# A change to a kernel

A Trainium2 kernel in raw Bass. Each change is traced through the code before it is run; then its result is given, and at the end why.

## The inputs

The reference program's inputs, by name, type and shape:

~~~text
x: float32 [2, 1024, 256]
ctx_1024: float32 [2, 154, 256]
mask_BxS2_bf1: bool [2, 154]
mask_Bx1xSxS2_if1: int32 [2, 1, 1024, 154]
L0_attn_W_DKV: float32 [256, 64]
L0_attn_W_UK: float32 [64, 256]
L0_attn_W_UV: float32 [64, 256]
L0_attn_W_UQ: float32 [256, 256]
L0_attn_W_O: float32 [256, 256]
L0_xattn_gm: float32 [256]
L0_xattn_bm: float32 [256]
L0_xattn_gl: float32 [256]
L0_xattn_bl: float32 [256]
L0_xattn_Wq: float32 [256, 1024]
L0_xattn_Wk: float32 [256, 1024]
L0_xattn_Wv: float32 [256, 1024]
L0_xattn_Wo: float32 [1024, 256]
L0_ffn_router_w: float32 [256, 8]
L0_ffn_router_b: float32 [8]
L0_ffn_expert_w: float32 [8, 256, 256]
L0_ffn_expert_b: float32 [8, 256]
L1_attn_Wqkv: float32 [768, 256]
L1_attn_bqkv: float32 [768]
L1_attn_Wproj: float32 [256, 256]
L1_attn_bproj: float32 [256]
L1_xattn_Wq: float32 [256, 256]
L1_xattn_bq: float32 [256]
L1_xattn_Wk: float32 [256, 256]
L1_xattn_bk: float32 [256]
L1_xattn_Wv: float32 [256, 256]
L1_xattn_bv: float32 [256]
L1_xattn_Wo: float32 [256, 256]
L1_xattn_bo: float32 [256]
L1_ffn_w_gate: int32 [768, 256]
L1_ffn_w_up: int32 [768, 256]
L1_ffn_w_down: int32 [256, 768]
L2_attn_in_proj_w: float32 [256, 1024]
L2_attn_conv_w: float32 [512, 4]
L2_attn_conv_b: float32 [512]
L2_attn_x_proj_w: float32 [512, 48]
L2_attn_dt_proj_w: float32 [16, 512]
L2_attn_dt_proj_b: float32 [512]
L2_attn_A_log: float32 [512, 16]
L2_attn_D: float32 [512]
L2_attn_out_proj_w: float32 [512, 256]
L2_attn_ln_g: float32 [256]
L2_attn_ln_b: float32 [256]
L2_attn_ff_w1: float32 [256, 1024]
L2_attn_ff_b1: float32 [1024]
L2_attn_ff_w2: float32 [1024, 256]
L2_attn_ff_b2: float32 [256]
L2_xattn_w_sim: float32 [768]
L2_xattn_b_sim: float32 [1]
L2_xattn_W_qv: float32 [1024, 256]
L2_xattn_b_qv: float32 [256]
L2_ffn_ln1_w: float32 [256]
L2_ffn_ln2_w: float32 [256]
L2_ffn_wq: float32 [256, 256]
L2_ffn_wk: float32 [256, 256]
L2_ffn_wv: float32 [256, 256]
L2_ffn_wo: float32 [256, 256]
L2_ffn_gate_w: float32 [8, 256]
L2_ffn_w1: float32 [8, 512, 256]
L2_ffn_w2: float32 [8, 256, 512]
L2_ffn_w3: float32 [8, 512, 256]
L3_attn_W_DQ: float32 [128, 16]
L3_attn_W_UQ: float32 [16, 128]
L3_attn_W_DKV: float32 [256, 16]
L3_attn_W_UKV: float32 [32, 256]
L3_attn_W_QR: float32 [64, 16]
L3_attn_W_KR: float32 [64, 16]
L3_attn_W_O: float32 [16, 16]
L3_attn_q_norm_w: float32 [16]
L3_attn_k_norm_w: float32 [16]
L3_xattn_Wq: float32 [256, 256]
L3_xattn_Wk: float32 [256, 256]
L3_xattn_Wv: float32 [256, 256]
L3_xattn_Wo: float32 [256, 256]
L3_xattn_bo: float32 [256]
L3_ffn_wq: float32 [256, 256]
L3_ffn_bq: float32 [256]
L3_ffn_wk: float32 [256, 256]
L3_ffn_bk: float32 [256]
L3_ffn_wv: float32 [256, 256]
L3_ffn_bv: float32 [256]
L3_ffn_wo: float32 [256, 256]
L3_ffn_bo: float32 [256]
L3_ffn_ln1_g: float32 [256]
L3_ffn_ln1_b: float32 [256]
L3_ffn_ln2_g: float32 [256]
L3_ffn_ln2_b: float32 [256]
L3_ffn_wr: float32 [256, 8]
L3_ffn_w1: float32 [8, 256, 1024]
L3_ffn_b1: float32 [8, 1024]
L3_ffn_w2: float32 [8, 1024, 256]
L3_ffn_b2: float32 [8, 256]
~~~

## The kernel

This version passes the check below. Parts that the changes do not touch are left out, as marked.

~~~python
from contextlib import ExitStack
import numpy as np
import concourse.bass as bass
from concourse import mybir
F32 = mybir.dt.float32
BF16 = mybir.dt.bfloat16
I32 = mybir.dt.int32
U8 = mybir.dt.uint8
F32R = mybir.dt.float32r
ALU = mybir.AluOpType
ACT = mybir.ActivationFunctionType
AX = mybir.AxisListType
NEG = -1e30
S = 1024
NT = 16
KC = 154
D = 256
QH = 96
QM = 98
LOW = 20500
# ... lines 21 to 25 left out
    def __init__(self, sem, unit=1):
        self.sem, self.unit, self.n, self.at = sem, unit, 0, {}
class Step:
    def __init__(self, inst):
        self.inst = inst
# ... lines 31 to 38 left out
    def __init__(self, real, own):
        self.real, self.own, self.past = real, own, {}
    def wait_ge(self, mark, key):
        if self.real is not None and self.past.get(id(mark), 0) < mark.at[key]:
            self.past[id(mark)] = mark.at[key]
            self.real.wait_ge(mark.sem, mark.at[key])
# ... lines 45 to 52 left out
    def matmul(self, *a, **k):
        return Step(self.real and self.real.matmul(*a, **k))
    def transpose(self, *a, **k):
        return Step(self.real and self.real.transpose(*a, **k))
    def activation(self, *a, **k):
        return Step(self.real and self.real.activation(*a, **k))
# ... lines 59 to 86 left out
class Heap:
    def __init__(self, view, lo, hi):
        self.view, self.lo, self.hi, self.at = view, lo, hi, lo
    def take(self, dims, dt=F32, p0=0, p1=128):
        n = int(np.prod(dims))
        off = self.at
        self.at += n if dt in (F32, I32, F32R) else (n + 1) // 2
        assert self.at <= self.hi, (self.at, self.hi)
        return self.view(off, dims, dt, p0, p1)
    def clear(self):
        self.at = self.lo
class Kernel:
# ... lines 99 to 103 left out
        with nc.sbuf_tensor("SC", [128, TOT - LOW], F32) as SC:
# ... lines 105 to 109 left out
        self.PS = ctx.enter_context(nc.psum_tensor("PS", [128, 8, 512], F32))
        self.split_scratch = False
        self.mm = Mark(ctx.enter_context(nc.semaphore("s_pe_results")))
        self.av = Mark(ctx.enter_context(nc.semaphore("s_act_results")))
        self.vv = Mark(ctx.enter_context(nc.semaphore("s_dve_results")))
# ... lines 115 to 118 left out
        self.WA = Heap(self.view, 10000, 16300)
        self.WB = [Heap(self.view, 16300, 18400), Heap(self.view, 18400, 20500)]
        self.scr = Heap(self.view, LOW, TOT)
        take = self.fixed.take
# ... lines 123 to 138 left out
    def view(self, off, dims, dt=F32, p0=0, p1=128):
# ... lines 140 to 171 left out
    def __init__(self, K, heap, name, dt=F32):
        self.n = K.ins[name].shape[1]
        self.at = heap.at
        self.to, self.src, self.ready = heap.take([self.n], dt), K.ins[name], K.load(f"d_{name}")
# ... lines 176 to 182 left out
class Norm(Stage):
    def __init__(self, K, tag, steps, mul=None, add=None, heap=None, weights=None):
        self.K, self.tag, self.steps, self.mul, self.add, self.weights = K, tag, steps, mul, add, weights
        self.src, self.xn = steps[0][1], steps[-1][2]
        heap = heap or K.scr
        at = heap.at
        self.st, self.sq, self.begin, self.lag = [], [], [], 0
        for kind, _, _, _ in steps:
            if kind == "ln":
                self.st.append((heap.take([NT, 6]), heap.take([NT, 2]), heap.take([NT]), heap.take([NT])))
                self.sq.append(None)
            else:
                self.st.append((None, heap.take([NT]), heap.take([NT]), heap.take([NT])))
                self.sq.append(heap.take([2, D]))
            self.begin.append(self.lag)
            self.lag += 1 if kind == "ln" else 2
        heap.at = at
        self.source = None
    def carried(self, host):
        host.next, self.source = self, host.sums
# ... lines 203 to 207 left out
    def root(self, e, r, g):
        vv, av, tag = self.K.vv, self.K.av, self.tag
        kind, src, _, eps = self.steps[r]
        st, mv, sd, rs = self.st[r]
        s_ = slice(4 * g, 4 * g + 4)
        if kind == "rms":
            e.wait_ge(av, (tag, r, "ms", 4 * g + 3))
            e.tensor_scalar(sd[:, s_], mv[:, s_], 1.0 / D, eps, ALU.mult, ALU.add).then_inc(vv, (tag, r, "var", g))
# ... lines 216 to 224 left out
    def scale(self, e, r, g):
        vv, tag = self.K.vv, self.tag
        kind, src, dst, _ = self.steps[r]
        st, mv, sd, rs = self.st[r]
        s_ = slice(4 * g, 4 * g + 4)
        e.wait_ge(self.K.av, (tag, r, "sd", g))
        e.reciprocal(rs[:, s_], sd[:, s_]).then_inc(vv, (tag, r, "rs", g))
        e.wait_ge(vv, (tag, r, "rs", g))
        for i in range(4 * g, 4 * g + 4):
            if kind == "ln":
                m = e.tensor_scalar(dst[:, i, :], src[:, i, :], mv[:, i, 0:1], rs[:, i:i + 1], ALU.subtract, ALU.mult)
            else:
                m = e.tensor_scalar(dst[:, i, :], src[:, i, :], rs[:, i:i + 1], None, ALU.mult)
            m.then_inc(vv, (tag, r, "xn", i))
    def tick_dve(self, e, t):
        for r, (kind, _, _, _) in enumerate(self.steps):
# ... lines 241 to 254 left out
        K, tag = self.K, self.tag
# ... lines 256 to 262 left out
        K, tag, sd = self.K, self.tag, self.st[r][2]
# ... lines 264 to 266 left out
        for r, (kind, _, _, _) in enumerate(self.steps):
# ... lines 268 to 274 left out
    def act_turned(self, e, k):
        K, tag = self.K, self.tag
        if self.weights is not None:
            e.wait_ge(self.weights.ready, "all")
        for c in range(2):
# ... lines 280 to 283 left out
            elif self.add is None:
                e.activation(dst, src, ACT.Copy, scale=self.mul(c)).then_inc(K.av, (tag, "T", k, c))
            else:
                e.activation(dst, src, ACT.Identity, scale=self.mul(c), bias=self.add(c)).then_inc(K.av, (tag, "T", k, c))
# ... lines 288 to 298 left out
    def pe_turn(self, e, k):
        K, tag = self.K, self.tag
        for c in range(2):
            for j in range(4):
                i = 4 * k + j
                e.wait_ge(K.vv, (tag, len(self.steps) - 1, "xn", i))
# ... lines 305 to 315 left out
    next = None
    def __init__(self, K, tag, O, wo, dst):
        self.K, self.tag, self.O, self.wo, self.dst = K, tag, O, wo, dst
        self.done = (K.mm, (tag, "o", 3, 1))
# ... lines 320 to 322 left out
        K, tag = self.K, self.tag
# ... lines 324 to 351 left out
        K, tag = self.K, self.tag
# ... lines 353 to 361 left out
        K, tag = self.K, self.tag
# ... lines 363 to 374 left out
class AddBias(Stage):
    def __init__(self, K, tag, dst, bias, ready=None):
        self.K, self.tag, self.dst, self.bias, self.ready = K, tag, dst, bias, ready
    def pool(self, e):
        if self.ready is not None:
            e.wait_ge(self.ready, "all")
        for k in range(4):
            v = self.dst[:, 4 * k:4 * k + 4, :]
            e.tensor_tensor(v, v, bc(self.bias.unsqueeze(1), [128, 4, D]), ALU.add).then_inc(self.K.gv, (self.tag, k))
class Meet(Stage):
    done = None
    def __init__(self, K, name):
        self.K, self.name = K, name
# ... lines 388 to 406 left out
    if K.tail is not None:
        norm.carried(K.tail)
        K.last.done = K.tail.done
    return norm
class Attention(Stage):
    has_post = False
    lead = 0.3
    def __init__(self, K, tag, KV, causal):
        self.K, self.tag, self.KV, self.causal = K, tag, KV, causal
        scr = K.scr
        self.qS = [scr.take([8, S], BF16) for _ in range(2)]
        kn = S if KV == S else 160
        self.kS = [scr.take([8, kn], BF16) for _ in range(2)]
        self.nk = (KV + 127) // 128
        self.vE = [scr.take([self.nk, 152]) for _ in range(2)]
        self.vh = [v[:, :, 0:136].rearrange("p t (h e) -> p t h e", e=17) for v in self.vE]
        self.P = [scr.take([4, 512]) for _ in range(2)]
        self.O = scr.take([NT, D])
        self.ST = [scr.take([2, 8, 104], BF16) for _ in range(3)]
        self.A = [scr.take([2, 8, 16]) for _ in range(3)]
        self.Oc = scr.take([512])
        self.Mst = [scr.take([4, 4, 32], BF16) for _ in range(2)]
        self.m2 = [scr.take([4, 4, 2]) for _ in range(2)]
        self.nm = scr.take([4, 4])
        self.ri = scr.take([4, 4, 1])
        self.mask = self.bias = None
        if KV == S:
# ... lines 434 to 443 left out
        self.steps = [(u, t) for u in range(len(self.units)) for t in range(self.tiles(u))]
# ... lines 445 to 462 left out
        for at, _, p in line:
            self.slots[max(0, int(at))].append(p)
        self.first = self.prep(0) + self.max_pieces(0) + [("fin1", 0), ("fin2", 0)]
# ... lines 466 to 497 left out
        K, tag = self.K, self.tag
# ... lines 499 to 512 left out
    def wait_segment_free(self, e, s):
        if s >= 2:
            e.wait_ge(self.K.mm, (self.tag, "pv", self.begin[4 * (s - 1)] // 2 - 1))
# ... lines 516 to 529 left out
        K = self.K
        b, hh = s // 2, s % 2
        t, rows, hq, hk = self.work[w]
# ... lines 533 to 541 left out
    def pe_piece(self, e, p):
        K, tag, PS = self.K, self.tag, self.K.PS
# ... lines 544 to 549 left out
        elif p[0] == "turn":
            _, s, w, z = p
            rows = self.work[w][1]
            ST = self.ST[self.number(s, w) % 3]
            pb = PS[:, self.bank(p), :].bitcast(BF16).rearrange("p (h n) -> p h n", h=8)
            e.wait_ge(K.gv, (tag, "parts", s, w))
# ... lines 556 to 560 left out
        elif p[0] == "max":
# ... lines 562 to 573 left out
            else:
                qt, jj = i // 2, i % 2
# ... lines 576 to 594 left out
        _, u, i, half = p
# ... lines 596 to 603 left out
    def pe_scores(self, e, n, jj):
        K, tag, PS = self.K, self.tag, self.K.PS
# ... lines 606 to 608 left out
        rows = min(128, self.KV - 128 * t)
        lo = self.first_query(u, t)
        diag = self.causal and t >= 4 * qb
        if n > 0:
            e.wait_ge(K.av, (tag, "exp", n - 1, jj))
# ... lines 614 to 624 left out
        m.then_inc(K.mm, (tag, "score", n, jj))
    def pe_values(self, e, n):
        K, tag = self.K, self.tag
        u, t = self.steps[n]
        s, g, qb = self.units[u]
        vE = self.vE[s % 2]
        lo = self.first_query(u, t)
        if t == 0 and u > 0:
            e.wait_ge(K.av, (tag, "Oc", u - 1))
        e.wait_ge(K.av, (tag, "exp", n, 1))
        for j in range(4):
            m = e.matmul(K.PS[32 * j:32 * j + 32, 4, lo:512], vE[:, t, 17 * (4 * g + j):17 * (4 * g + j) + 32], self.P[n % 2][:, j, lo:512],
                         start=t == 0, stop=t == self.tiles(u) - 1, tile_position=(0, 32 * j))
        m.then_inc(K.mm, (tag, "pv", n))
    def pe(self, e):
        e.wait_ge(self.K.gv, (self.tag, "filled"))
        for p in self.first:
            self.pe_piece(e, p)
        for n in range(len(self.steps)):
            for jj in range(2):
                self.pe_scores(e, n, jj)
                if jj == 1 and n > 0:
                    self.pe_values(e, n - 1)
                for p in self.slots[2 * n + jj]:
                    self.pe_piece(e, p)
        self.pe_values(e, len(self.steps) - 1)
        self.pe_piece(e, ("out", len(self.units) - 1))
    def act_piece(self, e, p):
        K, tag, PS = self.K, self.tag, self.K.PS
        if p[0] == "split":
            _, s, w = p
            b = s // 2
            t, rows, hq, hk = self.work[w]
            n = self.number(s, w)
            ps = PS[0:rows, self.bank(p), :]
            ST, a = self.ST[n % 3], self.A[n % 3]
            lo, hi = (0 if hq else 1), (2 if hk else 1)
            if self.bias is None:
# ... lines 663 to 667 left out
                if not self.has_post:
                    if n >= 3:
                        e.wait_ge(K.gv, (tag, "parts", *self.worked(n - 3)))
                    scale = {"scale": self.mask[2][:, 8 * b + t:8 * b + t + 1]} if self.mask is not None and hq else {}
                    e.activation(a[0:rows, lo:hi], ps[:, 128 * lo:128 * hi].rearrange("p (z h d) -> p z h d", h=8, d=16), ACT.Copy,
                                 **scale).then_inc(K.av, (tag, "aux", p))
# ... lines 674 to 702 left out
        _, s, w, z = p
        t, rows = self.work[w][0:2]
# ... lines 705 to 711 left out
    def act(self, e):
        K, tag, PS = self.K, self.tag, self.K.PS
        e.wait_ge(K.gv, (tag, "filled"))
        for p in self.first:
            self.act_piece(e, p)
        for n, (u, t) in enumerate(self.steps):
            rows = min(128, self.KV - 128 * t)
            lo = self.first_query(u, t)
            if n >= 2:
                e.wait_ge(K.mm, (tag, "pv", n - 2))
            for jj in range(2):
                e.wait_ge(K.mm, (tag, "score", n, jj))
                e.activation(self.P[n % 2][0:rows, 2 * jj:2 * jj + 2, lo:512], PS[0:rows, 2 * jj:2 * jj + 2, lo:512], ACT.Exp,
                             scale=0.25).then_inc(K.av, (tag, "exp", n, jj))
                if jj == 1 and t == 0 and u > 0:
                    self.act_sums(e, u - 1)
                for p in self.slots[2 * n + jj]:
                    self.act_piece(e, p)
        self.act_sums(e, len(self.units) - 1)
    def act_sums(self, e, u):
        K, tag = self.K, self.tag
        e.wait_ge(K.mm, (tag, "pv", self.begin[u + 1] // 2 - 1))
# ... lines 734 to 736 left out
    def parts(self, e, p, ps):
        K, tag = self.K, self.tag
        _, s, w = p
        t, rows, hq, hk = self.work[w]
        hh = s % 2
        a = self.A[self.number(s, w) % 3]
        lo, hi = (0 if hq else 1), (2 if hk else 1)
# ... lines 744 to 750 left out
    def dve_piece(self, e, p):
        K, tag, PS = self.K, self.tag, self.K.PS
        if p[0] == "split":
# ... lines 754 to 758 left out
            if self.bias is not None or self.has_post:
                if n >= 3:
                    e.wait_ge(K.gv, (tag, "parts", *self.worked(n - 3)))
# ... lines 762 to 818 left out
    def fill(self, e):
        K, tag = self.K, self.tag
        zero = self.vE + self.ST + self.Mst
        for k, v in enumerate(zero):
            e.memset(v, 0.0).then_inc(K.gv, (tag, "zero", k))
        full, part = self.KV // 128, self.KV % 128
        if part:
            for k, v in enumerate(self.P):
                e.memset(v, 0.0).then_inc(K.gv, (tag, "zero P", k))
        e.wait_ge(K.gv, (tag, "zero", len(zero) - 1))
# ... lines 829 to 834 left out
    def pool_piece(self, e, p):
        K, tag = self.K, self.tag
        if p[0] != "split":
            return
        _, s, w = p
        t, rows, hq, hk = self.work[w]
        n = self.number(s, w)
        ST, a = self.ST[n % 3], self.A[n % 3]
        lo, hi = (0 if hq else 1), (2 if hk else 1)
# ... lines 844 to 861 left out
        if hq:
            e.wait_ge(K.gv, (tag, "mid q", s, w))
            m = e.tensor_tensor(self.slot(ST, rows, 0, [5]), a[0:rows, 0], self.slot(ST, rows, 0, [3]), ALU.subtract)
            m.then_inc(K.gv, (tag, "lo q" if hk else "parts", s, w))
        if hk:
            e.wait_ge(K.gv, (tag, "mid k", s, w))
            e.tensor_tensor(self.slot(ST, rows, 1, [2]), a[0:rows, 1], self.slot(ST, rows, 1, [1]), ALU.subtract).then_inc(K.gv, (tag, "parts", s, w))
# ... lines 869 to 874 left out
class Fill(Stage):
    def __init__(self, att):
        self.att = att
    def pool(self, e):
        self.att.fill(e)
class Wait(Stage):
    def __init__(self, load, engines):
        self.load, self.engines = load, engines
    def pe(self, e):
        if "pe" in self.engines:
            e.wait_ge(self.load, "all")
    def act(self, e):
        if "act" in self.engines:
            e.wait_ge(self.load, "all")
    def dve(self, e):
        if "dve" in self.engines:
            e.wait_ge(self.load, "all")
    def pool(self, e):
        if "pool" in self.engines:
            e.wait_ge(self.load, "all")
    def sp(self, e):
        if "sp" in self.engines:
            e.wait_ge(self.load, "all")
# ... lines 898 to 903 left out
    def __init__(self, K):
        self.K = K
        self.c, self.x, self.t = K.load("d_const"), K.load("d_x"), K.load("d_ctx")
    def sp(self, e):
        K = self.K
# ... lines 909 to 914 left out
        K = self.K
# ... lines 916 to 945 left out
    def __init__(self, K, tag, dkv, ckv):
        self.K, self.tag, self.dkv, self.ckv = K, tag, dkv, ckv
    def pe(self, e):
        K = self.K
# ... lines 950 to 954 left out
        K = self.K
# ... lines 956 to 959 left out
        K = self.K
# ... lines 961 to 965 left out
    att = LatentAttention(K, "a0", S, True)
    att.views(w.to)
    att.ckv = K.scr.take([1024])
    K.tail = Project(K, "o0", att.O, rows_of(w.to[:, 1152:1664]), K.X)
# ... lines 970 to 972 left out
class Router:
    def __init__(self, K, tag):
        self.K, self.tag = K, tag
        take = K.scr.take
        self.l = take([NT, 8])
        self.mx, self.p, self.s, self.r = take([NT]), take([NT, 8]), take([NT]), take([NT])
    def pe_logits(self, e, wr, bias, norm=None):
        K = self.K
# ... lines 981 to 990 left out
        K = self.K
# ... lines 992 to 995 left out
        K, vv, tag = self.K, self.K.vv, self.tag
# ... lines 997 to 1006 left out
    def act_softmax(self, e):
        e.wait_ge(self.K.vv, (self.tag, "l-max"))
        e.activation(self.p, self.p, ACT.Exp).then_inc(self.K.av, (self.tag, "exp"))
# ... lines 1010 to 1022 left out
    next = None
    def __init__(self, K):
        self.K, self.w = K, K.W[2]
        self.done = (K.vv, ("2 sum", 4 * NT - 1, 1))
        w = self.w.to
        self.ew = w[:, 0:4096].rearrange("p (c e n) -> p c e n", c=2, e=8)
        self.rw = w[:, 4096:4112].rearrange("p (c n) -> p c n", c=2)
        self.rb = w[0:1, 4112:4120]
        self.eb = K.scr.take([D], F32, 0, 8)
        self.eb_ready = K.load("d_eb")
        self.router = Router(K, "r2")
        take = K.scr.take
        self.mx, self.sc, self.oh = take([NT]), take([NT, 8]), take([NT, 8])
        self.G = take([NT, 8])
        self.GT = take([2, 4, 128])
# ... lines 1038 to 1042 left out
        K, PS = self.K, self.K.PS
# ... lines 1044 to 1076 left out
        K = self.K
# ... lines 1078 to 1086 left out
        K, X, G, PS = self.K, self.K.X, self.G, self.K.PS
# ... lines 1088 to 1116 left out
    K.tail = st
    return [Norm(K, "n2", [layer(K.X, xn)]), Meet(K, "n2"), st]
class BatchAttention(Stage):
    def __init__(self, K):
        self.K, self.w = K, K.W[3]
        w = self.w.to
        self.wqkv = w[:, 0:1536].rearrange("p (c n) -> p c n", c=2)
        self.wo = rows_of(w[:, 1536:2048])
        take = K.scr.take
        self.rows = take([1024])
        self.rows_ready = K.load("d_pk3r")
        self.qk = [take([2, 768]) for _ in range(2)]
        self.pr = [take([2, 2, D]) for _ in range(2)]
        self.sc = [take([2, 2, 16]) for _ in range(2)]
        self.mx = [take([2, 16]) for _ in range(2)]
        self.ex = [take([2, 2, 16]) for _ in range(2)]
        self.O = take([NT, D])
# ... lines 1134 to 1136 left out
        K, PS = self.K, self.K.PS
# ... lines 1138 to 1149 left out
    def act(self, e):
        for i in range(8):
            e.wait_ge(self.K.vv, ("3 s-max", i))
            e.activation(self.ex[i % 2], self.sc[i % 2], ACT.Exp, scale=0.25).then_inc(self.K.av, ("3 exp", i))
    def dve(self, e):
        K, PS, vv = self.K, self.K.PS, self.K.vv
        e.wait_ge(self.rows_ready, "all")
        for i in range(8):
            x = i % 2
            qk, pr, sc, mx, ex = self.qk[x], self.pr[x], self.sc[x], self.mx[x], self.ex[x]
            if i >= 2:
                e.wait_ge(K.gv, ("3 pv", i - 2, 1))
# ... lines 1162 to 1183 left out
            for c in range(2):
                e.tensor_tensor(pr[:, 0, c].rearrange("p (h d) -> p h d", d=16), V[:, c].rearrange("p (h d) -> p h d", d=16),
                                bc(ex[:, 0, c].unsqueeze(2), [128, 16, 16]), ALU.mult).then_inc(vv, ("3 pv", i, c))
            e.wait_ge(vv, ("3 pv", i, 1))
            e.wait_ge(K.gv, ("3 pv", i, 1))
            for r in range(2):
                e.tensor_tensor(self.O[:, 8 * r + i, :], pr[:, r, 0], pr[:, r, 1], ALU.add).then_inc(vv, ("3 o", i, r))
    def pool(self, e):
        K = self.K
        for i in range(8):
# ... lines 1194 to 1196 left out
            for c in range(2):
                e.tensor_tensor(self.pr[x][:, 1, c].rearrange("p (h d) -> p h d", d=16), V[:, c].rearrange("p (h d) -> p h d", d=16),
                                bc(self.ex[x][:, 1, c].unsqueeze(2), [128, 16, 16]), ALU.mult).then_inc(K.gv, ("3 pv", i, c))
def stages_3(K):
    st = BatchAttention(K)
    norm = follow(K, Norm(K, "n3", [layer(K.X, st.O)]))
    K.tail = Project(K, "o3", st.O, st.wo, K.X)
    return [norm, Meet(K, "n3"), AddBias(K, "bias3", K.X, st.rows[:, 768:1024], st.rows_ready), st,
            Meet(K, "a3"), K.tail]
class Row(Stage):
    def __init__(self, K, name, n, heap=None):
        self.to, self.src, self.ready = (heap or K.scr).take([n]), K.ins[name], K.load(f"d_{name}")
    def sp(self, e):
        e.dma_start(self.to, self.src).then_inc(self.ready, "all")
def stages_4(K):
    w = K.W[4]
    row = Row(K, "pk4r", 1024)
    att = Attention(K, "a4", KC, False)
    att.wq = segments_of(w.to[:, 0:1536])
    att.bias = row.to[:, 0:768].rearrange("p (s n) -> p s n", s=2)
    norm = follow(K, Norm(K, "n4", [layer(K.X, K.view(LOW + 1024, [NT, D]))]))
    K.tail = Project(K, "o4", att.O, rows_of(w.to[:, 1536:2048]), K.X)
    K.early = Early()
    return [row, Fill(att), norm, Wait(w.ready, ("pe",)), Wait(row.ready, ("dve", "pool")), Meet(K, "n4"),
            att, AddBias(K, "bias4", K.X, row.to[:, 768:1024]), K.early, Meet(K, "a4"),
            K.tail]
class Early(Stage):
    def __init__(self):
        self.list = []
# ... lines 1226 to 1231 left out
class NormParts(Norm):
    def __init__(self, K, tag, src, xn):
        heap = K.scr
        self.hi, self.lo = heap.take([2, 2048], F32R), heap.take([2, 2048], F32R)
        super().__init__(K, tag, [layer(src, xn)])
    def act_turned(self, e, k):
        K, tag = self.K, self.tag
# ... lines 1239 to 1242 left out
        K, tag = self.K, self.tag
# ... lines 1244 to 1247 left out
                e.tensor_tensor(self.lo[:, c, s_], K.PS[:, 2 * k + c, :], self.hi[:, c, s_].bitcast(F32), ALU.subtract).then_inc(K.vv, (tag, "lo", k, c))
class Whole(Stage):
    def __init__(self, K, w):
        self.K, self.w, self.to = K, w, K.view(w.at, [w.n], F32R)
    def dve(self, e):
        e.wait_ge(self.w.ready, "all")
        for k in (0, 2):
            s_ = slice(1536 * k, 1536 * k + 1536)
            e.tensor_copy(self.to[:, s_], self.w.to[:, s_]).then_inc(self.K.vv, ("whole", k))
    def act(self, e):
        s_ = slice(1536, 3072)
        e.wait_ge(self.w.ready, "all")
        e.activation(self.to[:, s_], self.w.to[:, s_], ACT.Copy).then_inc(self.K.av, ("whole", 1))
class Swiglu(Stage):
    unit = 1.0 / 127.0
    next = None
    def __init__(self, K, tag, nf, norm, h, wg, wu, wd):
        self.K, self.tag, self.nf, self.norm, self.wg, self.wu, self.wd = K, tag, nf, norm, wg, wu, wd
        take = K.scr.take
        self.done = (K.mm, (tag, "down", 3, 1))
        self.h = h
        self.sg = [take([512]) for _ in range(2)]
        self.full = [take([512]) for _ in range(2)]
# ... lines 1271 to 1273 left out
        K, tag, PS, nf, x = self.K, self.tag, self.K.PS, self.nf, self.norm
# ... lines 1275 to 1311 left out
    def act(self, e):
        K, tag, nf = self.K, self.tag, self.nf
# ... lines 1314 to 1319 left out
        for n in range(4 * nf):
# ... lines 1321 to 1324 left out
            e.activation(self.sg[y], K.PS[:, 2 * (n % nf % 2), :], ACT.Silu, scale=self.unit).then_inc(K.av, (tag, "silu", n))
# ... lines 1326 to 1330 left out
    def dve(self, e):
        K, tag, X, nf = self.K, self.tag, self.K.X, self.nf
        def summed(k):
            for i2 in range(2):
                v = X[:, 4 * k + 2 * i2:4 * k + 2 * i2 + 2, :]
                e.wait_ge(K.mm, (tag, "down", k, i2))
                e.scalar_tensor_tensor(out=v, in0=K.PS[:, 4 + (2 * k + i2) % 4, :].rearrange("p (k c) -> p k c", k=2), scalar=self.unit, in1=v,
                                       op0=ALU.mult, op1=ALU.add).then_inc(K.vv, (tag, "sum", k, i2))
# ... lines 1339 to 1341 left out
            e.tensor_tensor(self.h[k % 2][1][:, f, :], self.full[n % 2], self.h[k % 2][0][:, f, :].bitcast(F32), ALU.subtract).then_inc(K.vv, (tag, "lo", k, f))
        for n in range(4 * nf):
            k, f = divmod(n, nf)
            e.wait_ge(K.mm, (tag, "up", n, 1))
            e.wait_ge(K.av, (tag, "silu", n))
            if n >= 2:
                e.wait_ge(K.vv, (tag, "lo", *divmod(n - 2, nf)))
            e.scalar_tensor_tensor(out=self.full[n % 2], in0=K.PS[:, 2 * (f % 2) + 1, :], scalar=self.unit, in1=self.sg[n % 2],
                                   op0=ALU.mult, op1=ALU.mult).then_inc(K.vv, (tag, "h", n))
            if n > 0:
                low(n - 1)
            if k > 0 and f == 3:
                summed(k - 1)
                if self.next is not None:
                    self.next.root(e, 0, k - 1)
        low(4 * nf - 1)
        if self.next is not None:
            for k in range(3):
                self.next.scale(e, 0, k)
        summed(3)
        if self.next is not None:
            self.next.root(e, 0, 3)
            self.next.scale(e, 0, 3)
def stages_5(K):
    w = K.W[5]
    whole = Whole(K, w)
    wg = whole.to[:, 0:1536].rearrange("p (c n) -> p c n", c=2)
    wu = whole.to[:, 1536:3072].rearrange("p (c n) -> p c n", c=2)
    wd = whole.to[:, 3072:4608].rearrange("p (f n) -> p f n", f=6)
    take = K.scr.take
    h = [[take([6, 512], F32R) for _ in range(2)] for _ in range(2)]
    norm = NormParts(K, "n5", K.X, K.view(K.scr.at + 8352, [NT, D]))
    take([160 + NT * D])
# ... lines 1375 to 1378 left out
    K.tail = Swiglu(K, "ffn5", 6, norm, h, lambda f, c: wg[:, c, 128 * f:128 * f + 128], lambda f, c: wu[:, c, 128 * f:128 * f + 128], lambda f: wd[:, f, :])
    return [whole, norm, K.tail]
class CrossNorm(Stage):
    def __init__(self, K, big):
        self.K, self.big = K, big
        self.ct = K.view(big.ct_at, [4, D])
        take = K.scr.take
        self.mk, self.mk8 = take([308]), take([308 // 4 + 1])
        self.st, self.mv, self.sd, self.rs = take([4, 6]), take([4, 2]), take([4]), take([4])
        self.ready = K.load("d_ctx1")
    def act(self, e):
        K, g = self.K, self.big
# ... lines 1391 to 1400 left out
    def dve(self, e):
        K, g, ct = self.K, self.big, self.ct
# ... lines 1403 to 1413 left out
        for b in range(2):
            for r in (32, 96):
                e.tensor_copy(g.aK[b][r:r + 1, S:S + KC], self.mk[0:1, KC * b:KC * b + KC]).then_inc(K.vv, ("1 mask row", b, r))
# ... lines 1417 to 1422 left out
        K = self.K
# ... lines 1424 to 1429 left out
class BigRows(Stage):
    def __init__(self, K, big, ctx):
        self.K, self.big = K, big
        self.ct, self.mk8, self.ready = ctx.ct, ctx.mk8, ctx.ready
    def sp(self, e):
        K, ctx = self.K, self.K.ins["ctx"]
        e.wait_ge(K.gv, "1 zero ct")
# ... lines 1437 to 1440 left out
    def pool(self, e):
        K, g = self.K, self.big
        e.memset(self.ct, 0.0).then_inc(K.gv, "1 zero ct")
        for b in range(2):
            e.memset(g.aK[b], 0.0).then_inc(K.gv, ("1 zero aK", b))
        e.memset(g.mQ, 0.0).then_inc(K.gv, "1 zero mQ")
        e.memset(g.Mst, 0.0).then_inc(K.gv, "1 zero Mst")
        for y in range(2):
            e.memset(g.vE[y][:, 9], 0.0).then_inc(K.gv, ("1 zero vE", y))
        e.wait_ge(K.gv, ("1 zero vE", 1))
# ... lines 1451 to 1460 left out
class BigCross(Stage):
    stretches = ((0, 0), (1, 0), (1, 1), (1, 2), (0, 1))
    pairs = 16
    rows = [128] * 9 + [26]
    context = ((0, 1, 2), (3, 4, 5), (6, 7))
    def __init__(self, K):
        self.K = K
# ... lines 1468 to 1474 left out
        self.hi, self.lo = ([], []), ([], [])
# ... lines 1476 to 1480 left out
        take = K.scr.take
# ... lines 1482 to 1486 left out
        self.P = [take([2, 512]) for _ in range(4)]
        self.vE = [take([10, 128]) for _ in range(2)]
# ... lines 1489 to 1499 left out
        self.first = [("proj", 0, i) for i in range(5)] + [("v", 0, 0)] + [("proj", 1, i) for i in range(5)] + [("v", 0, 1), ("v", 0, 2)]
# ... lines 1501 to 1528 left out
        self.banks, self.before = {}, {}
# ... lines 1530 to 1563 left out
        K = self.K
# ... lines 1565 to 1580 left out
        K, PS = self.K, self.K.PS
# ... lines 1582 to 1624 left out
        K, PS = self.K, self.K.PS
        _, pr, i = p
# ... lines 1627 to 1644 left out
        K, PS = self.K, self.K.PS
# ... lines 1646 to 1655 left out
    def pe_values(self, e, pr, d):
        K = self.K
        for z in range(2):
            t = 2 * (d % 5) + z
            e.wait_ge(K.av, ("1 exp", pr, d, z))
            if t == 0:
                e.wait_ge(K.av, ("v", pr, 2, "all"))
                if (pr, d) != (0, 0):
                    e.wait_ge(K.av, ("1 Oc", *self.half_before(pr, d // 5)))
            for j in range(2):
                m = e.matmul(K.PS[64 * j:64 * j + 64, 4, :], self.vE[pr % 2][:, t, 64 * j:64 * j + 64], self.P[self.buffer(pr, d, z)][:, j, :], start=t == 0,
                             stop=t == 9, tile_position=(0, 64 * j))
        m.then_inc(K.mm, ("1 pv", pr, d))
# ... lines 1669 to 1694 left out
    def act_piece(self, e, p):
# ... lines 1696 to 1704 left out
        elif p[0] == "v":
# ... lines 1706 to 1708 left out
            vE = self.vE[pr % 2].rearrange("p t d -> p (t d)")
# ... lines 1710 to 1789 left out
    def dve_add(self, e, pr, d):
# ... lines 1791 to 1796 left out
        P = self.P[self.buffer(pr, d, 1)]
# ... lines 1798 to 1843 left out
    def pool(self, e):
        K = self.K
        for pr, d in self.turns():
# ... lines 1847 to 1850 left out
            P = self.P[self.buffer(pr, d, 0)]
# ... lines 1852 to 1871 left out
class Mamba(Stage):
    passes = 4
    def __init__(self, K):
# ... lines 1875 to 1877 left out
        parts = []
# ... lines 1879 to 2464 left out
    def __init__(self, K, tag, nf, w1, w2, b1):
        self.done = (K.mm, (tag, "down", 3, 1))
        self.K, self.tag, self.nf, self.w1, self.w2, self.b1 = K, tag, nf, w1, w2, b1
        self.hT = [K.scr.take([nf, 512]) for _ in range(2)]
# ... lines 2469 to 2522 left out
def stages_6(K):
    w, wb = K.W[6]
    at = K.scr.at
    first = follow(K, Norm(K, "n6", [layer(K.X, K.view(LOW + 27000, [NT, D]))], heap=Heap(K.view, LOW + 31100, LOW + 31400)))
# ... lines 2527 to 2533 left out
    every_ = ("pe", "act", "dve", "pool")
# ... lines 2535 to 2693 left out
    def __init__(self, K, fused):
        self.K, self.f = K, fused
# ... lines 2696 to 2709 left out
    def __init__(self, K, fused):
        self.K, self.f = K, fused
        self.done = (K.mm, ("7 o", 7))
# ... lines 2713 to 2745 left out
def stages_7(K):
    f = Fused(K)
    every_ = ("pe", "act", "dve", "pool")
# ... lines 2749 to 2753 left out
    def __init__(self, K, tag, ohs):
        self.K, self.tag, self.ohs = K, tag, ohs
        take = K.scr.take
        self.loc = [take([8, NT]) for _ in range(2)]
        self.tot = [take([8, NT + 1]) for _ in range(2)]
        self.of = [take([8, NT + 1]) for _ in range(2)]
        self.on = take([NT + 1])
        self.count = self.of[1][:, :, NT]
# ... lines 2762 to 2794 left out
    def __init__(self, K, tag, tiles, bank, room, there, back):
        self.K, self.tag, self.n, self.bank, self.there, self.back = K, tag, tiles, bank, there, back
        take = K.scr.take
        self.iota, self.edge, self.code = take([128]), take([tiles]), take([2])
        self.a, self.b, self.whole = take([2, NT]), take([2, NT]), take([NT], I32)
        self.f, self.out_of, self.row = take([2 * tiles]), take([tiles]), take([tiles], I32)
        self.ob = [room.take([NT, 128], BF16) for _ in range(2)]
        self.oa = [room.take([NT, 2 * tiles], BF16) for _ in range(2)]
        self.eq = take([NT, tiles])
        self.stored = K.load(f"d_rows{tag}")
        self.home = [K.load(f"d_home{tag}_{k}") for k in range(8)]
# ... lines 2806 to 2892 left out
class Zero(Stage):
    def __init__(self, K, slots, zt):
        self.K, self.slots, self.zt, self.zeroed = K, slots, zt, K.load(f"d_zero{slots.tag}")
    def pool(self, e):
        e.memset(self.zt, 0.0).then_inc(self.K.gv, (self.slots.tag, "zt"))
    def sp(self, e):
        e.wait_ge(self.K.gv, (self.slots.tag, "zt"))
        self.slots.sp_zero(e, self.zt, self.zeroed)
class TopTwo(Stage):
# ... lines 2902 to 2938 left out
    def pool(self, e):
# ... lines 2940 to 2951 left out
        for k in range(2):
            e.memset(self.XE[k], 0.0).then_inc(K.gv, ("8 zero XE", k))
# ... lines 2954 to 2957 left out
        e.wait_ge(K.gv, ("8 zero XE", 1))
        e.wait_ge(K.vv, ("s8", "row"))
# ... lines 2960 to 3021 left out
    def act(self, e):
        K, PS = self.K, self.K.PS
        e.wait_ge(K.vv, "8 m2-m1")
        e.activation(self.g2[:, 1, :], self.g2[:, 1, :], ACT.Exp).then_inc(K.av, "8 gate exp")
# ... lines 3026 to 3042 left out
    def dve(self, e):
# ... lines 3044 to 3066 left out
        e.tensor_scalar(self.wif, self.wif, 7.0, 128.0, ALU.min, ALU.mult).then_inc(vv, "8 row")
        e.wait_ge(vv, "8 row")
# ... lines 3069 to 3109 left out
                turned(j + 1)
        self.slots.dve_home(e, self.yz, self.g2, self.next)
def stages_8(K):
    w = K.W[8]
    K.WA.clear()
    H = K.WA.take([NT, D])
    l1, l2 = w.to[:, 2048:2050], w.to[:, 2050:2052]
    att = Attention(K, "a8", S, False)
    att.wq = segments_of(w.to[:, 0:1536])
    every_ = ("pe", "act", "dve", "pool")
    first = follow(K, Norm(K, "n8", [layer(K.X, H), rms(H, att.O, 1e-5)], mul=lambda c: l1[:, c:c + 1], weights=w))
    out = [Wait(w.ready, every_), Fill(att), first, Meet(K, "n8"), att, Meet(K, "a8")]
    project = Project(K, "o8", att.O, rows_of(w.to[:, 1536:2048]), H)
    K.scr.clear()
    yz = K.scr.take([NT, 2, D])
    xn = K.view(LOW, [NT, D])
    norm = Norm(K, "n8b", [rms(H, xn, 1e-5)], mul=lambda c: l2[:, c:c + 1])
    norm.carried(project)
    moe = TopTwo(K, H, norm, yz, Heap(K.view, LOW + NT * D, LOW + 2 * NT * D))
# ... lines 3129 to 3132 left out
class ShortAttention(Attention):
# ... lines 3134 to 3144 left out
    def parts(self, e, p, ps):
# ... lines 3146 to 3156 left out
class Ranks(Stage):
    def __init__(self, K, att):
        self.K, self.att = K, att
        self.sq = [att.P[0][:, x, :].rearrange("p (s n) -> p s n", s=2) for x in range(2)]
        self.sd = att.P[1].rearrange("p a b -> p (a b)")[:, 0:NT * 32]
# ... lines 3162 to 3186 left out
    def dve(self, e):
# ... lines 3188 to 3201 left out
        e.reciprocal(rq, self.sd).then_inc(vv, "9 root")
class ShortOut(Stage):
    next = None
    def __init__(self, K, att):
        self.K, self.att = K, att
        self.done = (K.mm, ("9 o", 7))
# ... lines 3208 to 3245 left out
                self.next.tick_dve(e, k)
def stages_9(K):
    w = K.W[9]
    K.WA.clear()
    sm = K.WA.take([80])
    BD = K.WA.take([5, 8, 16])
    RQ = K.WA.take([NT, 2, 16])
    att = ShortAttention(K, "a9", S, True)
    att.views(w.to)
    att.sm, att.BD, att.RQ, att.flat = sm, BD, RQ, BD.rearrange("p z h d -> p (z h d)")
    every_ = ("pe", "act", "dve", "pool")
    norm = follow(K, Norm(K, "n9", [layer(K.X, att.O)]))
    K.tail = ShortOut(K, att)
    return [Wait(w.ready, every_), Fill(att), norm, Meet(K, "n9"), Ranks(K, att), Meet(K, "ranks"), att, Meet(K, "a9"),
            K.tail]
class MaskLoads(Stage):
    def __init__(self, K, b1, row):
        self.K, self.b1, self.row = K, b1, row
        self.ready = K.load("d_p10")
    def sp(self, e):
        K = self.K
        e.dma_start(self.row, K.ins["pk10r"]).then_inc(self.ready, "row")
# ... lines 3268 to 3271 left out
class Masks(Stage):
    def __init__(self, K, b1, an, mq, mT):
        self.K, self.b1, self.an, self.mq, self.mT = K, b1, an, mq, mT
    def dve(self, e):
# ... lines 3276 to 3282 left out
        e.tensor_tensor(self.mq, b1, bc(self.an.unsqueeze(2), [128, NT, KC]), ALU.mult).then_inc(vv, "10 mq")
# ... lines 3284 to 3302 left out
def stages_10(K):
    w = K.W[10]
    take = K.scr.take
    b1, an = take([NT, KC]), take([NT])
    mq, mT = take([NT, KC], BF16), take([2, 2048], BF16)
    row = take([256])
    loads = MaskLoads(K, b1, row)
    at = K.scr.at
    att = Attention(K, "a10", KC, False)
    norm = follow(K, Norm(K, "n10", [layer(K.X, K.view(at, [NT, D]))]))
    K.tail = Project(K, "o10", att.O, rows_of(w.to[:, 1536:2048]), K.X)
    att.wq = segments_of(w.to[:, 0:1536])
    att.mask = (mq, mT, an)
    every_ = ("pe", "act", "dve", "pool")
    return [loads, Fill(att), norm, Wait(w.ready, every_), Wait(loads.ready, every_), Meet(K, "n10"),
            Masks(K, b1, an, mq, mT), Meet(K, "masks"), att, AddBias(K, "bias10", K.X, row), Meet(K, "a10"),
            K.tail]
class Capacity(Stage):
    def __init__(self, K, H, norm, slots, yz, ring, zeroed):
        self.K, self.H, self.norm, self.xn, self.slots, self.yz, self.ring, self.zeroed = K, H, norm, norm.xn, slots, yz, ring, zeroed
# ... lines 3323 to 3364 left out
    def pool(self, e):
# ... lines 3366 to 3375 left out
        for k in range(2):
            e.memset(self.XE[k], 0.0).then_inc(K.gv, ("11 zero XE", k))
        e.wait_ge(self.zeroed, "all")
        e.wait_ge(sl.stored, "all")
        e.wait_ge(K.gv, ("11 zero XE", 1))
        e.wait_ge(K.vv, ("s11", "row"))
# ... lines 3382 to 3443 left out
    def dve(self, e):
# ... lines 3445 to 3456 left out
        for z, oh in enumerate((self.oh1, self.oh2)):
# ... lines 3458 to 3462 left out
            e.scalar_tensor_tensor(out=loc, in0=e512, scalar=512.0, in1=loc, op0=ALU.mult, op1=ALU.add).then_inc(vv, ("11 row", z))
            e.wait_ge(vv, ("11 row", z))
# ... lines 3465 to 3504 left out
        def summed(x):
            b2 = self.ring[x % 2][:, 4104:4360]
            e.wait_ge(self.w2_ready[x % 2], x)
            for i2 in range(2):
                if x >= 2:
                    e.wait_ge(self.y_gone[x % 2], x - 2)
                e.wait_ge(K.mm, ("11 down", x, i2))
                e.tensor_tensor(self.Y[x % 2][:, 2 * i2:2 * i2 + 2, :], PS[:, 4 + i2, :].rearrange("p (k c) -> p k c", k=2),
                                bc(b2.unsqueeze(1), [128, 2, D]), ALU.add).then_inc(vv, ("11 Y", x, i2))
# ... lines 3514 to 3529 left out
    def __init__(self, moe):
        self.moe = moe
# ... lines 3532 to 3534 left out
            self.moe.load_w2(e, x)
def stages_11(K):
    w = K.W[11]
    K.WA.clear()
    H = K.WA.take([NT, D])
    lw = w.to[:, 2048:2056].rearrange("p (z c) -> p z c", z=4)
    zt = K.WA.take([1024])
    row = Row(K, "pk11r", 1024, K.WA)
    att = Attention(K, "a11", S, False)
    att.wq = segments_of(w.to[:, 0:1536])
    att.bias = row.to[:, 0:768].rearrange("p (s n) -> p s n", s=2)
    every_ = ("pe", "act", "dve", "pool")
    att_at = K.scr.at
    K.scr.clear()
    ring = [K.scr.take([4360]) for _ in range(2)]
    yz = K.scr.take([NT, 2, D])
    xn = K.view(LOW + 8720, [NT, D])
    slots = Slots(K, "s11", 32, 5, Heap(K.view, LOW + 8720 + NT * D, LOW + 8720 + 2 * NT * D), K.xg, K.yg)
    zero = Zero(K, slots, zt)
    norm = Norm(K, "n11b", [layer(H, xn)], mul=lambda c: lw[:, 2, c:c + 1], add=lambda c: lw[:, 3, c:c + 1])
    moe = Capacity(K, H, norm, slots, yz, ring, zero.zeroed)
    moe_at, K.scr.at = K.scr.at, att_at
    first = follow(K, Norm(K, "n11", [layer(K.X, H), layer(H, K.view(LOW, [NT, D]))], mul=lambda c: lw[:, 0, c:c + 1],
                           add=lambda c: lw[:, 1, c:c + 1], heap=Heap(K.view, LOW + 32000, LOW + 32700), weights=w))
    project = Project(K, "o11", att.O, rows_of(w.to[:, 1536:2048]), H)
    norm.carried(project)
    meet = Meet(K, "o11")
    meet.done = project.done
    out = [row, zero, Fill(att), Wait(w.ready, every_), Wait(row.ready, every_), first, Meet(K, "n11"), att, AddBias(K, "bias11", H, row.to[:, 768:1024]), Meet(K, "a11"),
           project, meet]
    K.scr.at = moe_at
    return out + [FirstExperts(moe), norm, moe]
class End(Stage):
    def __init__(self, K):
        self.K, self.ready, self.early = K, K.load("d_out"), False
# ... lines 3570 to 3580 left out
def weights(K, q, own):
# ... lines 3582 to 3606 left out
    heap = K.WB[0] if q in (3, 8, 10) else K.WB[1]
# ... lines 3608 to 3770 left out
~~~

## The check

Each version is built for the chip and then run in the instruction-level simulator with its race detector on. The run must end, and the outputs must be finite and agree with the reference within bounds. A version can fail by a data race, a semaphore race, a deadlock, NaN or inf, wrong values, a read of memory that it has not written, or a refusal by the build. The simulator fills memory that was never written with NaN and refuses most reads of bytes that still belong to an earlier tile.

## Change 1, to the kernel above

~~~diff
--- before.py
+++ after.py
@@ -411,7 +411,7 @@
 class Attention(Stage):
     has_post = False
     lead = 0.3
-    def __init__(self, K, tag, KV, causal):
+    def __init__(self, K, tag, KV, causal, third=None, parts=None):
         self.K, self.tag, self.KV, self.causal = K, tag, KV, causal
         scr = K.scr
         self.qS = [scr.take([8, S], BF16) for _ in range(2)]
@@ -421,9 +421,12 @@
         self.vE = [scr.take([self.nk, 152]) for _ in range(2)]
         self.vh = [v[:, :, 0:136].rearrange("p t (h e) -> p t h e", e=17) for v in self.vE]
         self.P = [scr.take([4, 512]) for _ in range(2)]
+        if third is not None:
+            self.P.append(third.take([4, 512]))
+        self.pair = len(self.P) - 1
         self.O = scr.take([NT, D])
         self.ST = [scr.take([2, 8, 104], BF16) for _ in range(3)]
-        self.A = [scr.take([2, 8, 16]) for _ in range(3)]
+        self.A = [(parts or scr).take([2, 8, 16]) for _ in range(3)]
         self.Oc = scr.take([512])
         self.Mst = [scr.take([4, 4, 32], BF16) for _ in range(2)]
         self.m2 = [scr.take([4, 4, 2]) for _ in range(2)]
@@ -633,7 +636,7 @@
             e.wait_ge(K.av, (tag, "Oc", u - 1))
         e.wait_ge(K.av, (tag, "exp", n, 1))
         for j in range(4):
-            m = e.matmul(K.PS[32 * j:32 * j + 32, 4, lo:512], vE[:, t, 17 * (4 * g + j):17 * (4 * g + j) + 32], self.P[n % 2][:, j, lo:512],
+            m = e.matmul(K.PS[32 * j:32 * j + 32, 4, lo:512], vE[:, t, 17 * (4 * g + j):17 * (4 * g + j) + 32], self.P[n % len(self.P)][:, j, lo:512],
                          start=t == 0, stop=t == self.tiles(u) - 1, tile_position=(0, 32 * j))
         m.then_inc(K.mm, (tag, "pv", n))
     def pe(self, e):
@@ -643,11 +646,13 @@
         for n in range(len(self.steps)):
             for jj in range(2):
                 self.pe_scores(e, n, jj)
-                if jj == 1 and n > 0:
-                    self.pe_values(e, n - 1)
+                if jj == 1 and n > 0 and n % self.pair == 0:
+                    for m in range(n - self.pair, n):
+                        self.pe_values(e, m)
                 for p in self.slots[2 * n + jj]:
                     self.pe_piece(e, p)
-        self.pe_values(e, len(self.steps) - 1)
+        for m in range(len(self.steps) - self.pair, len(self.steps)):
+            self.pe_values(e, m)
         self.pe_piece(e, ("out", len(self.units) - 1))
     def act_piece(self, e, p):
         K, tag, PS = self.K, self.tag, self.K.PS
@@ -717,11 +722,11 @@
         for n, (u, t) in enumerate(self.steps):
             rows = min(128, self.KV - 128 * t)
             lo = self.first_query(u, t)
-            if n >= 2:
-                e.wait_ge(K.mm, (tag, "pv", n - 2))
+            if n >= len(self.P):
+                e.wait_ge(K.mm, (tag, "pv", n - len(self.P)))
             for jj in range(2):
                 e.wait_ge(K.mm, (tag, "score", n, jj))
-                e.activation(self.P[n % 2][0:rows, 2 * jj:2 * jj + 2, lo:512], PS[0:rows, 2 * jj:2 * jj + 2, lo:512], ACT.Exp,
+                e.activation(self.P[n % len(self.P)][0:rows, 2 * jj:2 * jj + 2, lo:512], PS[0:rows, 2 * jj:2 * jj + 2, lo:512], ACT.Exp,
                              scale=0.25).then_inc(K.av, (tag, "exp", n, jj))
                 if jj == 1 and t == 0 and u > 0:
                     self.act_sums(e, u - 1)
@@ -1211,7 +1216,7 @@
 def stages_4(K):
     w = K.W[4]
     row = Row(K, "pk4r", 1024)
-    att = Attention(K, "a4", KC, False)
+    att = Attention(K, "a4", KC, False, K.scr)
     att.wq = segments_of(w.to[:, 0:1536])
     att.bias = row.to[:, 0:768].rearrange("p (s n) -> p s n", s=2)
     norm = follow(K, Norm(K, "n4", [layer(K.X, K.view(LOW + 1024, [NT, D]))]))
@@ -3114,7 +3119,7 @@
     K.WA.clear()
     H = K.WA.take([NT, D])
     l1, l2 = w.to[:, 2048:2050], w.to[:, 2050:2052]
-    att = Attention(K, "a8", S, False)
+    att = Attention(K, "a8", S, False, K.WA)
     att.wq = segments_of(w.to[:, 0:1536])
     every_ = ("pe", "act", "dve", "pool")
     first = follow(K, Norm(K, "n8", [layer(K.X, H), rms(H, att.O, 1e-5)], mul=lambda c: l1[:, c:c + 1], weights=w))
@@ -3250,7 +3255,7 @@
     sm = K.WA.take([80])
     BD = K.WA.take([5, 8, 16])
     RQ = K.WA.take([NT, 2, 16])
-    att = ShortAttention(K, "a9", S, True)
+    att = ShortAttention(K, "a9", S, True, K.WA)
     att.views(w.to)
     att.sm, att.BD, att.RQ, att.flat = sm, BD, RQ, BD.rearrange("p z h d -> p (z h d)")
     every_ = ("pe", "act", "dve", "pool")
@@ -3308,7 +3313,7 @@
     row = take([256])
     loads = MaskLoads(K, b1, row)
     at = K.scr.at
-    att = Attention(K, "a10", KC, False)
+    att = Attention(K, "a10", KC, False, K.scr)
     norm = follow(K, Norm(K, "n10", [layer(K.X, K.view(at, [NT, D]))]))
     K.tail = Project(K, "o10", att.O, rows_of(w.to[:, 1536:2048]), K.X)
     att.wq = segments_of(w.to[:, 0:1536])
@@ -3538,9 +3543,10 @@
     K.WA.clear()
     H = K.WA.take([NT, D])
     lw = w.to[:, 2048:2056].rearrange("p (z c) -> p z c", z=4)
-    zt = K.WA.take([1024])
+    spare = Heap(K.view, LOW + NT * D, LOW + 2 * NT * D)
+    zt = spare.take([1024])
     row = Row(K, "pk11r", 1024, K.WA)
-    att = Attention(K, "a11", S, False)
+    att = Attention(K, "a11", S, False, K.scr, K.WA)
     att.wq = segments_of(w.to[:, 0:1536])
     att.bias = row.to[:, 0:768].rearrange("p (s n) -> p s n", s=2)
     every_ = ("pe", "act", "dve", "pool")
@@ -3551,16 +3557,17 @@
     xn = K.view(LOW + 8720, [NT, D])
     slots = Slots(K, "s11", 32, 5, Heap(K.view, LOW + 8720 + NT * D, LOW + 8720 + 2 * NT * D), K.xg, K.yg)
     zero = Zero(K, slots, zt)
+    zeroed = Wait(zero.zeroed, ("act", "dve"))
     norm = Norm(K, "n11b", [layer(H, xn)], mul=lambda c: lw[:, 2, c:c + 1], add=lambda c: lw[:, 3, c:c + 1])
     moe = Capacity(K, H, norm, slots, yz, ring, zero.zeroed)
     moe_at, K.scr.at = K.scr.at, att_at
     first = follow(K, Norm(K, "n11", [layer(K.X, H), layer(H, K.view(LOW, [NT, D]))], mul=lambda c: lw[:, 0, c:c + 1],
-                           add=lambda c: lw[:, 1, c:c + 1], heap=Heap(K.view, LOW + 32000, LOW + 32700), weights=w))
+                           add=lambda c: lw[:, 1, c:c + 1], heap=spare, weights=w))
     project = Project(K, "o11", att.O, rows_of(w.to[:, 1536:2048]), H)
     norm.carried(project)
     meet = Meet(K, "o11")
     meet.done = project.done
-    out = [row, zero, Fill(att), Wait(w.ready, every_), Wait(row.ready, every_), first, Meet(K, "n11"), att, AddBias(K, "bias11", H, row.to[:, 768:1024]), Meet(K, "a11"),
+    out = [row, zero, Fill(att), Wait(w.ready, every_), Wait(row.ready, every_), first, Meet(K, "n11"), zeroed, att, AddBias(K, "bias11", H, row.to[:, 768:1024]), Meet(K, "a11"),
            project, meet]
     K.scr.at = moe_at
     return out + [FirstExperts(moe), norm, moe]
~~~

### Trace

1. The diff, in order.
- `Attention.__init__`: new `third` and `parts` heaps. An optional third P buffer of 4×512 = 2048 words is taken before `self.O`. `self.pair = len(self.P) - 1`. The A buffers may come from `parts`.
- `pe_values`: reads `P[n % len(self.P)]`.
- `pe`: issues values in groups of `pair`, on bank 4, mark `mm` "pv".
- `act`: waits for "pv" n − len(P) and writes `P[n % len(P)]`.
- `stages_4`, `stages_10`: third P from `K.scr`. `stages_8`, `stages_9`: from `K.WA`.
- `stages_11`: third P from `K.scr`, A from `K.WA`. `zt` and the n11 statistics move to `spare` (LOW+4096..8192). New `Wait(zero.zeroed, ("act","dve"))`.

2. Does grouping drop or repeat a "pv"? With three buffers, pair = 2. At n=0 and n=1 nothing is issued. At n=2, after `pe_scores(2,1)`, values 0 and 1 go out; at n=4, values 2 and 3. With N steps, N even, n=N−2 issues N−4 and N−3, and the tail issues N−2 and N−1. Units have 8 tiles (S), 2 tiles (KC, nk=2), or 4 and 8 if causal units stop at the diagonal, as `diag` suggests, so N is even. With two buffers pair is 1 and the old order returns. The sequence is complete.

3. Can ACT and PE block each other? Exp 3 waits for pv 0, issued at n=2 after scores 2, which need exp 1. Exp 5 waits for pv 2, issued at n=4 after scores 4, which need exp 3; exp 3 needs pv 0. At a unit start n, `act_sums` waits for pv n−1. Since n is even, PE issues it at the same place as before, after scores (n,1). Value n with t==0 waits for "Oc" only at n+2, after ACT has issued it. `wait_segment_free` also names a last step of a unit, whose place did not move. No cycle.

4. Is P reused too early? Exp 3 writes P[0] after pv 0 has read it, and exp 4 writes P[1] after pv 1. The "pv" increment is attached to the last matmul, and matmuls complete in program order, as the Trainium skill's TensorE page says. Closed by `if n >= len(self.P): e.wait_ge(...)`.

5. What do partial tiles read? For KC = 154, tile 1 has 26 rows and `pe_values` reads all 128. With a ring of two, P[1] always held tile 1. With three, n=3 (tile 1) uses P[0], whose rows 26..127 hold exponentials of n=0. Those are finite, and `vE` is zero-filled, so the products are zero provided the ones column covers only `part` rows. The lines that set it are left out. `fill` enumerates `self.P`, so the third buffer is also cleared; no NaN from it.

6. Space in WA (6300 words). a8: 4096+2048 = 6144. a9: 80+640+512+2048 = 3280. a11: 4096+1024+768 = 5888. All fit. In scr, a11 takes 31392−768+2048 = 32672 words by the printed takes; the old norm heap ended at 32700. TOT and lines 434 to 443 are left out, so that sum cannot be finished. A4 reaches 1024+24704 = 25728 and a10 6016+24704 = 30720, well below.

7. Layer 11's moved scratch. `zt` is at LOW+4096..5120 and the statistics (320 words) at 5120..5440. Both lie in a11's `qS[1]` (4096..8192). The statistics are finished at `Meet(K, "n11")`. The DMA's reads of `zt` are covered by the new Wait on ACT and DVE, the engines that evacuate PSUM; GpSimd has no access to PSUM. Against layer 10, mT occupies 3712..5760 and is finished before `Meet(K, "a10")`, ahead of project o10. The O of a10 is now 22240..26336, away from these ranges.

8. The same question for each place where O moved: does the next layer's norm, carried by the Project, write where O still lies? `carried` sets `host.next`, and the host's DVE runs the next norm's roots and scales between its own sums. Unless something orders its writes after PE's reads of O, such a norm's statistics and xn must therefore stay clear of the host's O.
- o3 with n4: O3 is 6464..10560, xn 1024..5120, statistics from 25728. Clear.
- layer 9 with n10: O9 is 22912..27008 (third P is in WA), xn 6016..10112, statistics from 30720. Clear.
- o4 with n5: row 1024, qS 8192, kS 1280, vE 608, then P. Old P 4096 put O at LOW+15200..19296. New P 6144 puts O at LOW+17248..21344.

9. Layer 5's layout is untouched. `h` takes 4×3072 = 12288 words, `hi` and `lo` take 8192 (12288..20480), statistics follow at 20480..20640, and xn is at 12288+8352 = 20640..24736. The old O ended at 19296, below both. The new O overlaps the statistics in words 3232..3392 of O, tiles 12 and 13, and overlaps xn in words 3392..4096, tiles 13 to 15.

10. Is there an order that saves it? The o4 project must read O tiles 12 to 15 for k=3. A carried norm's first group of statistics follows the k=0 sum, and nothing printed makes that DVE write wait for PE's k=3 reads. `[whole, norm, K.tail]` has no Meet between norm and tail, and the `Meet(K, "a4")` lies before the project. The binding of n5 to o4 would sit in lines 1375 to 1378, which are left out. Reserving xn and statistics beyond the old O fits the carried form. Were the norm not carried, it would start after the last sum and be ordered. `hi` and `lo` overlapped O already, but they are written only after PE turns xn, later in PE's stream.

11. Weighing. Ring, grouping and zero wait hold. The shifted O of layer 4 under n5's statistics and xn is the fault most likely to be met: DVE writes to SBUF that PE has yet to read, or may be reading. The detector should report this before values are compared; a chain through PSUM reuse that orders them wrongly would give wrong values instead. What remains open is the hidden binding and the scratch total of layer 11.

Verdict before the run: it fails with a data race (chance of passing: 30 in 100).

### Result

The version failed with a data race.

~~~text
RaceCondition: Single-core race (core 0)
READ(SC) without proper synchronization with prior op WRITE(SC) which is DVE instruction #2296, but this READ is only synchronized with DVE instructions through #2293.
Prior Instruction I-42387 : DVE BNStats wait:S[s_dve_results]>=2295 out=[dt.float32@SC_set+20480:[[32700, 128], [1, 6]]] in=[dt.float32@AR_set:[[20500, 128], [1, 256]]]  update:S[s_dve_results]++1
Current Instruction I-11484 :  PE Matmult out=[dt.float32@PS_set+1536:[[4096, 128], [1, 128]]] in=[dt.float32@AR_set+8192:[[20500, 128], [1, 128]], dt.float32@SC_set+20448:[[32700, 128], [1, 128]]] start_tensor_calc=True stop_tensor_calc=True is_transpose=True tile_size=(128, 128) tile_position=(0, 0) 
~~~

## Trying a fix

Step 9 found it: DVE #2296, the BNStats into SC+20480, starts n5's statistics, while PE transposes SC+20448..20576 of a4's O, word 3200, tile 12. Taking `third` before `self.O` set it off; the take belongs after `self.ri`, restoring O in a4, a10 and a11.

~~~diff
--- before.py
+++ after.py
@@ -422,7 +422,4 @@
         self.vh = [v[:, :, 0:136].rearrange("p t (h e) -> p t h e", e=17) for v in self.vE]
         self.P = [scr.take([4, 512]) for _ in range(2)]
-        if third is not None:
-            self.P.append(third.take([4, 512]))
-        self.pair = len(self.P) - 1
         self.O = scr.take([NT, D])
         self.ST = [scr.take([2, 8, 104], BF16) for _ in range(3)]
@@ -433,4 +430,7 @@
         self.nm = scr.take([4, 4])
         self.ri = scr.take([4, 4, 1])
+        if third is not None:
+            self.P.append(third.take([4, 512]))
+        self.pair = len(self.P) - 1
         self.mask = self.bias = None
         if KV == S:
~~~

O of a4 returns to 15200..19296, below n5's statistics at 20480 and xn at 20640. Its third P takes 23680..25728; n5's xn overlaps that, but its uses precede `Meet(K, "a4")`. Every heap total stays the same, and n4's statistics remain at 25728. The open risk is a hidden second race, most likely in layer 11, where `zt`, the n11 statistics and A moved. Passing is more likely than not. Chance of passing: 72 in 100.

The patched version passed the check.

The pass confirms that taking the third P after `self.ri` removes the race and that no second fault shows in this check; the patched version was not run on a chip. It cures the fault: O of a4 is back at 15200..19296, clear of n5's statistics and xn. Nothing of the change is given up, and no wait is added. That `Meet(K, "a4")` orders the third P's uses before n5's xn rests partly on left-out lines.

## Why change 1 failed

The rule is the message's: a read must be ordered with a write of the same bytes. Before the change, O of layer 4 ended at 19296, 1184 words below n5's statistics, and that gap kept n5's statistics and xn off O. `hi` and `lo` overlapped O then. In change 1 O starts at 17248, past the end of `hi` at 16384, so only `lo` overlaps it; in the patched version both do again. A chip would be harmed, because its engines run in parallel and order only through semaphores, so statistics can replace O before PE reads it.

The trace in hindsight. The trace's verdict was right, by the true cause. Steps 8 to 10 decided it: they compared the moved O with n5's fixed places and found no wait of the DVE write on PE's k=3 reads.

The failing run supports the carried binding of n5, which step 10 inferred across left-out lines. The message's SC row of 32700 words, and a build that got through, settle step 6's open question: layer 11 fits, with 32672 words by the printed takes and at most 28 more in the lines left out.

The failing run stopped in layer 4's projection. The patched version keeps the ring, the grouping and layer 11's moved scratch, and it passed, so steps 2 to 5 and 7 agree with its result, the unseen ones column of step 5 included. No run tested any of these hunks alone.

To carry over. When a buffer is inserted ahead of others in a bump heap, recompute the addresses of all that follow and compare them with the fixed offsets of the next stage, especially where that stage's work is carried into the previous one with no meeting point between.
